# A change to a kernel

A Trainium2 kernel in raw Bass. Each change is traced through the code before it is run; then its result is given, and at the end why.

## The reference

~~~python
import numpy as np
import jax
import jax.numpy as jnp
def _softmax(x, axis=-1):
    return jax.nn.softmax(x, axis=axis)
def _gelu(x):
    return jax.nn.gelu(x, approximate=True)
def _silu(x):
    return jax.nn.silu(x)
def _sigmoid(x):
    return jax.nn.sigmoid(x)
def _layernorm(x, axis=-1, eps=1e-05):
    m = jnp.mean(x, axis=axis, keepdims=True)
    v = jnp.var(x, axis=axis, keepdims=True)
    return (x - m) / jnp.sqrt(v + eps)
def _scatter_add(tgt, idx, src, axis=0):
    return tgt.at[idx].add(src)
def _segment_sum(src, seg, n):
    return jax.ops.segment_sum(src, seg, n)
kernel_name = 'mk_rec_standalone_d1_rec_r8_1f0f46'
def setup_inputs(seed: int=0):
    np.random.seed(seed)
    _w = jnp.asarray
    def _rec_inputs():
        import jax
        import jax.numpy as jnp
        _rk = jax.random.key(seed)
        r_hist_items = -0.000161372 + 0.999968 * jax.random.normal(jax.random.fold_in(_rk, 1), (512, 200, 128), jnp.float32)
        r_hist_mask = jax.random.bernoulli(jax.random.fold_in(_rk, 2), 0.5013, (512, 200))
        r_hist_age_hours = jax.random.uniform(jax.random.fold_in(_rk, 3), (512, 200), jnp.float32, 0.0, 168)
        r_hist_popularity = jax.random.uniform(jax.random.fold_in(_rk, 4), (512, 200), jnp.float32, 0.0, 0.999999)
        return (r_hist_items, r_hist_mask, r_hist_age_hours, r_hist_popularity)
    r_hist_items, r_hist_mask, r_hist_age_hours, r_hist_popularity = _rec_inputs()
    def _L0_rec_setup():
        import jax, jax.numpy as jnp
        import numpy as np
        B, T, D = (512, 200, 128)
        K_SHORT = 5
        key = jax.random.key(seed)
        ks = jax.random.split(key, 8)
        hist_items = jax.random.normal(ks[0], (B, T, D), dtype=jnp.float32)
        hist_mask = jax.random.randint(ks[1], (B, T), 0, 2).astype(bool)
        hist_mask = hist_mask.at[:, 0].set(True)
        hist_age_hours = jax.random.uniform(ks[2], (B, T), dtype=jnp.float32) * 168.0
        hist_popularity = jax.random.uniform(ks[3], (B, T), dtype=jnp.float32)
        s = 1.0 / float(np.sqrt(D))
        Wq = jax.random.normal(ks[4], (D, D), dtype=jnp.float32) * s
        Wk = jax.random.normal(ks[5], (D, D), dtype=jnp.float32) * s
        Wv = jax.random.normal(ks[6], (D, D), dtype=jnp.float32) * s
        gate_w = jax.random.normal(ks[7], (1, 2), dtype=jnp.float32) * 0.5
        gate_b = jnp.zeros((1,), dtype=jnp.float32)
        ln_gamma = jnp.ones((D,), dtype=jnp.float32)
        ln_beta = jnp.zeros((D,), dtype=jnp.float32)
        decay_alpha = jnp.asarray(0.05, dtype=jnp.float32)
        return {'hist_items': hist_items, 'hist_mask': hist_mask, 'hist_age_hours': hist_age_hours, 'hist_popularity': hist_popularity, 'Wq': Wq, 'Wk': Wk, 'Wv': Wv, 'gate_w': gate_w, 'gate_b': gate_b, 'ln_gamma': ln_gamma, 'ln_beta': ln_beta, 'decay_alpha': decay_alpha}
    _L0_rec_all = _L0_rec_setup()
    _L0_rec_in = {k: v for k, v in _L0_rec_all.items() if k in ('Wq', 'Wk', 'Wv', 'gate_w', 'gate_b', 'ln_gamma', 'ln_beta', 'decay_alpha')}
    del _L0_rec_all
    return {'r_hist_items': r_hist_items, 'r_hist_mask': r_hist_mask, 'r_hist_age_hours': r_hist_age_hours, 'r_hist_popularity': r_hist_popularity, 'L0_rec_Wq': _L0_rec_in['Wq'], 'L0_rec_Wk': _L0_rec_in['Wk'], 'L0_rec_Wv': _L0_rec_in['Wv'], 'L0_rec_gate_w': _L0_rec_in['gate_w'], 'L0_rec_gate_b': _L0_rec_in['gate_b'], 'L0_rec_ln_gamma': _L0_rec_in['ln_gamma'], 'L0_rec_ln_beta': _L0_rec_in['ln_beta'], 'L0_rec_decay_alpha': _L0_rec_in['decay_alpha']}
def reference(r_hist_items, r_hist_mask, r_hist_age_hours, r_hist_popularity, L0_rec_Wq, L0_rec_Wk, L0_rec_Wv, L0_rec_gate_w, L0_rec_gate_b, L0_rec_ln_gamma, L0_rec_ln_beta, L0_rec_decay_alpha):
    import jax
    import jax.numpy as jnp
    def _L0_rec_ref(hist_items, hist_mask, hist_age_hours, hist_popularity, Wq, Wk, Wv, gate_w, gate_b, ln_gamma, ln_beta, decay_alpha):
        import jax, jax.numpy as jnp
        import numpy as np
        B, T, D = (512, 200, 128)
        K_SHORT = 5
        dt = hist_items.dtype
        maskf = hist_mask.astype(dt)
        alpha = jax.nn.softplus(decay_alpha) + 1e-06
        decay = jnp.exp(-alpha * hist_age_hours) * maskf
        mean_hist = (hist_items * maskf[..., None]).sum(1) / (maskf.sum(1, keepdims=True) + 1e-06)
        q = mean_hist @ Wq.T
        k = jnp.einsum('btd,ed->bte', hist_items, Wk)
        v = jnp.einsum('btd,ed->bte', hist_items, Wv)
        scale = 1.0 / float(np.sqrt(hist_items.shape[-1]))
        scores = jnp.einsum('bd,btd->bt', q, k) * scale + jnp.log(decay + 1e-12)
        scores = jnp.where(hist_mask, scores, -jnp.inf)
        attn = jax.nn.softmax(scores, axis=-1)
        long_term = jnp.einsum('bt,btd->bd', attn, v)
        cnt = jnp.maximum(hist_mask.sum(1), 1)
        K = min(K_SHORT, hist_items.shape[1])
        ar = jnp.arange(hist_items.shape[1])[None, :]
        lastk = (ar >= cnt[:, None] - K) & (ar < cnt[:, None])
        lk = lastk.astype(dt)
        denom = jnp.maximum(lk.sum(1, keepdims=True), 1.0)
        short_term = (hist_items * lk[..., None]).sum(1) / denom
        mean_pop = (hist_popularity * lk).sum(1) / denom[:, 0]
        mean_rec = (hist_age_hours * lk).sum(1) / denom[:, 0]
        ctx = jnp.stack([mean_pop, mean_rec], axis=-1)
        g = jax.nn.sigmoid(ctx @ gate_w.T + gate_b)
        user = g * short_term + (1.0 - g) * long_term
        mu = user.mean(-1, keepdims=True)
        var = user.var(-1, keepdims=True)
        return (user - mu) / jnp.sqrt(var + 1e-05) * ln_gamma + ln_beta
    y = _L0_rec_ref(r_hist_items, r_hist_mask, r_hist_age_hours, r_hist_popularity, L0_rec_Wq, L0_rec_Wk, L0_rec_Wv, L0_rec_gate_w, L0_rec_gate_b, L0_rec_ln_gamma, L0_rec_ln_beta, L0_rec_decay_alpha)
    return y
_drawn_inputs = setup_inputs
def setup_inputs(seed=0):
    import zlib
    import numpy as np
    out = dict(_drawn_inputs(seed))
    spreads = {'L0_rec_ln_gamma': (1.0, 0.2), 'L0_rec_ln_beta': (0.0, 0.1)}
    factors = {'r_hist_popularity': 64.0, 'L0_rec_gate_w': 8.0}
    for name, (base, spread) in spreads.items():
        noise = np.random.default_rng([zlib.crc32(name.encode()), seed]).standard_normal(out[name].shape)
        drawn = base * np.exp(spread * noise) if base else spread * noise
        out[name] = jnp.asarray(drawn.astype(out[name].dtype))
    for name, factor in factors.items():
        out[name] = (out[name] * factor).astype(out[name].dtype)
    return out
~~~

## The kernel

This version passes the check below. Parts that the changes do not touch are left out, as marked.

~~~python
import concourse.bass as bass
from concourse import mybir
from concourse.alu_op_type import AluOpType as ALU
from contextlib import ExitStack
F32 = mybir.dt.float32
U8 = mybir.dt.uint8
I32 = mybir.dt.int32
U32 = mybir.dt.uint32
ACT = mybir.ActivationFunctionType
AX = mybir.AxisListType
NUSER, NITEM, D = 512, 200, 128
P = 128
LAST = 5
PU = 8
ROWS = NITEM // PU
TU = P // PU
NTILE = NUSER // TU
PAIR = 2
NPAIR = NTILE // PAIR
GP = 4
NGROUP = NPAIR // GP
SLOTS = GP * PAIR
PROWS = PAIR * ROWS
CG = 4
# ... lines 25 to 37 stand in the diff
def build(nc, items, mask, age, pop, Wq, Wk, Wv, gate_w, gate_b, gamma, beta, decay_alpha, out):
    items_t = items.rearrange("u t d -> (u t d)").rearrange("(g p n) -> g p n", p=P, n=ROWS * D)
    items_rows = items.rearrange("u t d -> (u t) d")
    mask_t = mask.rearrange("u t -> (u t)").rearrange("(g p r) -> p g r", p=P, r=ROWS)
    age_t = age.rearrange("u t -> (u t)").rearrange("(g p r) -> p g r", p=P, r=ROWS)
# ... lines 43 to 45 left out
    with ctx:
        def sb(name, shape, dt=F32):
            return ctx.enter_context(nc.sbuf_tensor(name, shape, dt))
        def bank(name):
            return ctx.enter_context(nc.psum_tensor(name, [P, 512], F32))
        def sem(name):
            return ctx.enter_context(nc.semaphore(name))
        x = sb("x", [P, SLOTS, ROWS * D])
        wq, wk, wv = sb("wq", [P, D]), sb("wk", [P, D]), sb("wv", [P, D])
        wqk, wv_t = sb("wqk", [P, D]), sb("wv_t", [P, D])
        ident = sb("ident", [P, P])
        ones = sb("ones", [P, 1])
        own = sb("own", [P, TU])
        fold = sb("fold", [P, 2, TU])
        own_rows = sb("own_rows", [P, CG * 2, TU])
        gam, bet = sb("gam", [P, D]), sb("bet", [P, D])
        gw, gb, da = sb("gw", [P, 2]), sb("gb", [P, 1]), sb("da", [P, 1])
        mask_p = sb("mask_p", [P, NTILE, ROWS], U8)
        mask_f = sb("mask_f", [P, NTILE, ROWS])
        mask_u = sb("mask_u", [P, NGROUP, NITEM], U8)
        age_p = sb("age_p", [P, NTILE * ROWS])
        decay = sb("decay", [P, NTILE * ROWS])
        hide = sb("hide", [P, NTILE * ROWS])
        pop_taken, age_taken = sb("pop_taken", [P, NGROUP, LAST]), sb("age_taken", [P, NGROUP, LAST])
        pos = sb("pos", [P, NGROUP, LAST])
        valid = sb("valid", [P, NGROUP, LAST])
        pop_valid, age_valid = sb("pop_valid", [P, NGROUP, LAST]), sb("age_valid", [P, NGROUP, LAST])
        cnt_p = sb("cnt_p", [P, NTILE])
        st = sb("st", [P, 16, NGROUP])
        soft = sb("soft", [P, 8])
        stay_ = sb("stay", [P, NGROUP])
        junk_v = sb("junk_v", [P, PAIR, DOTS, D])
        first_row = sb("first_row", [P, NGROUP], U32)
        user0 = sb("user0", [P, NGROUP])
        group_row = sb("group_row", [P, 1], U32)
        taken = sb("taken", [P, LAST, D])
        lw = sb("lw", [P, NGROUP, LAST])
        short = sb("short", [P, D])
        mblk = sb("mblk", [P, 2, PAIR, ROWS, TU])
        pblk = sb("pblk", [P, 2, PAIR, ROWS, TU])
        sums = sb("sums", [P, PAIR, 2 * D])
        cnt_rows = sb("cnt_rows", [P, NTILE])
# ... lines 88 to 103 stand in the diff
        rden, long_scale = sb("rden", [P, 1]), sb("long_scale", [P, 1])
        att_t = sb("att_t", [P, P])
        user = sb("user", [P, D])
        bn = sb("bn", [P, 6])
        mv = sb("mv", [P, 2])
        vare, half, rstd = sb("vare", [P, 1]), sb("half", [P, 1]), sb("rstd", [P, 1])
# ... lines 110 to 122 stand in the diff
        last_gathered = sem("last_gathered")
        pool_setup, dve_setup, act_setup = sem("pool_setup"), sem("dve_setup"), sem("act_setup")
# ... lines 125 to 130 stand in the diff
        mask_ready = sem("mask_ready")
        mblk_ready = sem("mblk_ready")
        sum_done, sum_copied = sem("sum_done"), sem("sum_copied")
# ... lines 134 to 152 stand in the diff
            for k in range(first, GP):
                step(0, k)
            with eng.Fori(1, groups) as g:
                for k in range(GP):
                    step(g, k)
            for s in range(groups * GP, last_step + 1):
                step(s // GP, s % GP)
        def has(s, back, n=NPAIR):
            return not isinstance(s, int) or 0 <= s - back < n
        def rows(i, a, b):
            return x[:, i, a * D:b * D].rearrange("p (r d) -> p r d", d=D)
        @block.sync
        def _(sp):
            def store(q):
                sp.wait_ge(y_ready, q + 1)
                sp.dma_start(out[bass.ds(q * P, P), :], y[:, bass.ds(q, 1), :].rearrange("p q d -> p (q d)")
                             ).then_inc(y_stored, 16)
            def load(s, k, t):
                i = k * PAIR + t
                sp.dma_start(x[:, i, :], items_t[bass.ds(s * PAIR + t, 1), :, :].rearrange("g p n -> (g p) n")
                             ).then_inc(x_loaded[i], 16)
            def step(g, k):
                s = g * GP + k
                for t in range(PAIR):
                    if has(s, GP):
                        sp.wait_ge(wx_done, (s - GP) * PAIR + t + 1)
                    load(s, k, t)
            sp.dma_start(mask_p[:, :, :], mask_t).then_inc(ld_mask_p, 16)
            for dst, src in ((wq, Wq), (wk, Wk), (wv, Wv)):
                sp.dma_start(dst[:, :], src).then_inc(ld_weights, 16)
            sp.dma_start(mask_u[:, :, :], mask_n).then_inc(ld_mask_u, 16)
            load(0, 0, 0)
            sp.dma_start(gw[:, :], gate_w.broadcast_to([P, 2])).then_inc(ld_small, 16)
            for dst, src in ((da, decay_alpha), (gb, gate_b), (gam, gamma), (bet, beta)):
                sp.dma_start(dst[:, :], src.unsqueeze(0).broadcast_to([P, src.shape[0]])).then_inc(ld_small, 16)
            load(0, 0, 1)
            sp.dma_start(age_p[:, :].rearrange("p (g r) -> p g r", r=ROWS), age_t).then_inc(ld_age_p, 16)
            load(1, 1, 0)
            sp.wait_ge(last_gathered, 2 * NGROUP * 16)
            load(1, 1, 1)
            steps(sp, step, NPAIR - 1, first=2)
            for q in range(NGROUP):
                store(q)
            sp.wait_ge(y_stored, 16 * NGROUP)
        @block.gpsimd
        def _(pool):
            made = [0]
            def link(ins):
                made[0] += 1
                ins.then_inc(pool_setup, 1)
                pool.wait_ge(pool_setup, made[0])
            def select(ap, op, pattern, base, mult, fill):
                link(nc.gpsimd.affine_select(out=ap, in_=ap, compare_op=op, fill=fill, base=base,
                                             pattern=pattern, channel_multiplier=mult))
            def build_mblk(s, k):
                for t in range(PAIR):
                    if has(s, 2):
                        pool.wait_ge(sum_done, (s - 2) * PAIR + t + 1)
                    m = mask_f[:, bass.ds(s * PAIR + t, 1), :].rearrange("p g r -> p (g r)")
                    nc.gpsimd.tensor_tensor(mblk[:, k % 2, t, :, :], own[:, :].unsqueeze(1).broadcast_to([P, ROWS, TU]),
# ... lines 213 to 229 stand in the diff
                                            query[:, k % 2, t, :].unsqueeze(1).broadcast_to([P, b - a, D]),
                                            ALU.mult).then_inc(gprod_ready, 1)
            def inverse_deviation(q):
                pool.wait_ge(var_ready, q + 1)
                nc.gpsimd.tensor_tensor(rstd[:, :], vare[:, :], half[:, :], ALU.pow).then_inc(rstd_ready, 1)
            link(nc.gpsimd.memset(own[:, :], 1.0))
            select(own[:, :], ALU.is_ge, [[-PU, TU]], 0, 1, 0.0)
            select(own[:, :], ALU.is_ge, [[PU, TU]], PU - 1, -1, 0.0)
            link(nc.gpsimd.memset(ident[:, :], 0.0))
            select(ident[:, :], ALU.not_equal, [[-1, P]], 0, 1, 1.0)
            link(nc.gpsimd.iota(user0[:, :], [[NITEM * P, NGROUP]], base=0, channel_multiplier=NITEM,
                                allow_small_or_imprecise_dtypes=True))
            link(nc.gpsimd.iota(pos[:, :, :], [[0, NGROUP], [1, LAST]], base=0, channel_multiplier=0,
                                allow_small_or_imprecise_dtypes=True))
            link(nc.gpsimd.tensor_copy(own_rows[:, :, :], own[:, :].unsqueeze(1).broadcast_to([P, CG * 2, TU])))
            pool.wait_ge(mask_ready, 1)
            build_mblk(0, 0)
            link(nc.gpsimd.memset(fold[:, :, :].rearrange("p a u -> p (a u)"), 0.0))
            for c in range(CG):
                select(fold[:, :, :], ALU.not_equal, [[-TU, 2], [-1, TU]], -32 * c, 1, 1.0)
            link(nc.gpsimd.memset(ones[:, :], 1.0))
            link(nc.gpsimd.memset(half[:, :], -0.5))
            def gather(g):
                if has(g, 1):
                    pool.wait_ge(short_part, g * LAST)
                nc.gpsimd.tensor_copy(group_row[:, :], first_row[:, bass.ds(g, 1)]).then_inc(row_copied, 1)
                pool.wait_ge(row_copied, g + 1)
                pool.sem_inc(pool_passed, 1)
                nc.gpsimd.indirect_dma_start(
                    out=taken[:, :, :].rearrange("p i d -> p (i d)"), out_offset=None, in_=items_rows,
                    in_offset=bass.IndirectOffsetOnAxis(ap=group_row[:, :], axis=0)).then_inc(gathered, 16)
            def step(g, k):
                s = g * GP + k
                if has(s, 1):
                    products(s - 1, k - 1, 1)
# ... lines 265 to 268 left out
                if has(s, 0):
                    products(s, k, 0)
                if k == 0 and has(s, 0):
                    gather(g)
                if k == 3 and has(g, 1, NGROUP):
                    inverse_deviation(g - 1)
            pool.wait_ge(rows_ready, 1)
            for q in range(NGROUP):
                for dst, src in ((pop_taken, pop_rows), (age_taken, age_rows)):
                    nc.gpsimd.indirect_dma_start(
                        out=dst[:, q, :], out_offset=None, in_=src,
                        in_offset=bass.IndirectOffsetOnAxis(ap=first_row[:, q:q + 1], axis=0)).then_inc(last_gathered, 16)
            steps(pool, step, NPAIR + 3, groups=NGROUP - 1)
            assert made[0] == POOL_CONSTANTS
        @block.tensor
        def _(pe):
            def sum_rows(dst, blk, i, k, t, ms=range(NPROD)):
                for m in ms:
                    n = min(2, ROWS - 2 * m)
                    c = 32 * (m % CG)
                    ins = nc.tensor.matmul(dst[c:c + n * TU, 0:n * D],
                                           blk[:, k % 2, t, 2 * m:2 * m + n, :].rearrange("p r u -> p (r u)"),
                                           x[:, i + t, 2 * m * D:(2 * m + n) * D],
                                           start=(m < CG), stop=(m >= NPROD - CG))
# ... lines 293 to 307 stand in the diff
                    pe.wait_ge(wx_copied, s * PAIR + t + 1)
                    for rr in range(2):
                        ins = nc.tensor.matmul(ps_group[:, c + t * TU:c + (t + 1) * TU], src[:, t, rr * D:(rr + 1) * D],
                                               fold[:, rr, :], start=(rr == 0), stop=(rr == 1))
                return ins
            def masked_sums(s, g, k, t):
# ... lines 314 to 317 left out
                sum_rows(ps_sum[t], mblk, k * PAIR, k, t).then_inc(sum_done, 1)
            def weighted_sums(s, k, t, ms=range(NPROD)):
                if ms[0] == 0:
                    pe.wait_ge(pblk_ready, s * PAIR + t + 1)
                    if has(s, 1):
                        pe.wait_ge(wx_copied, (s - 1) * PAIR + t + 1)
# ... lines 324 to 346 stand in the diff
                        fold_rows(s - 3, PUSERS * ((k - 3) % GP), wx).then_inc(wx_folded, 1)
                    if has(s, back):
                        weighted_sums(s - back, k - back, u, range(CUT_SUMS))
                    if has(s, 0):
# ... lines 351 to 358 stand in the diff
                        weighted_sums(s - back, k - back, u, range(CUT_MEAN, NPROD))
                    if t == 0 and k == 2 and has(g, 1, NGROUP):
                        pe.wait_ge(wsum_ready, g)
                        nc.tensor.matmul(ps_fin[:, 0:1], wsum_blk[:, :, :].rearrange("p t u -> p (t u)"), ones[:, :],
                                         start=True, stop=True).then_inc(den_done, 1)
                    if t == 0 and k == 3 and has(g, 1, NGROUP):
# ... lines 365 to 369 left out
            nc.tensor.matmul(ps_fin[:, 0:D], wq[:, :], wk[:, :], start=True, stop=True)
            nc.tensor.transpose(ps_fin[:, 128:256], wv[:, :], ident[:, :]).then_inc(wqk_done, 1)
# ... lines 372 to 374 left out
            nc.tensor.matmul(ps_fin[:, 0:NTILE], own_rows[:, :, :].rearrange("p c u -> p (c u)"), cnt_p[:, :],
                             start=True, stop=True).then_inc(cnt_spread, 1)
# ... lines 377 to 395 stand in the diff
                    act.wait_ge(mean_done, (s - 1) * PAIR + t + 1)
                nc.scalar.activation(sums[:, t, :], ps_sum[t][:, 0:2 * D], ACT.Copy,
                                     scale=rcnt_rows[:, bass.ds(s * PAIR + t, 1)]).then_inc(sum_copied, 1)
            def copy_weighted(s, t):
                if t == 0 and has(s, 1):
                    act.wait_ge(wx_folded, s)
                act.wait_ge(wx_done, s * PAIR + t + 1)
# ... lines 403 to 459 stand in the diff
            nc.scalar.activation(soft[:, 3:4], soft[:, 2:3], ACT.Ln).then_inc(sp_ln, 1)
            act.wait_ge(rcnt_rows_ready, 1)
            step(0, 0)
# ... lines 463 to 468 stand in the diff
            steps(act, step, NPAIR + 2, first=2)
        @block.vector
        def _(dve):
            made = [0]
            def link(ins):
                made[0] += 1
                ins.then_inc(dve_setup, 1)
                dve.wait_ge(dve_setup, made[0])
            V = nc.vector
            CNT, LOW, FIRST, DEN, RDEN, SPOP, SAGE, T0, T1, Z, ZNEG, ZABS, EZNEG, EZABS, GATE, GDIV = (
                st[:, n, :] for n in range(16))
            def setup_early():
                dve.wait_ge(ld_mask_p, 16)
                V.tensor_copy(mask_f[:, :, :], mask_p[:, :, :]).then_inc(mask_ready, 1)
                V.tensor_reduce(cnt_p[:, :], mask_p[:, :, :], AX.X, ALU.add).then_inc(cnt_ready, 1)
                dve.wait_ge(ld_mask_u, 16)
                link(V.tensor_reduce(CNT, mask_u[:, :, :], AX.X, ALU.add))
                link(V.tensor_scalar(CNT, CNT, 1.0, None, ALU.max))
                link(V.tensor_scalar(LOW, CNT, -float(LAST), None, ALU.add))
                link(V.tensor_scalar(FIRST, LOW, 0.0, None, ALU.max))
                dve.wait_ge(pool_setup, POOL_IOTA)
                V.tensor_tensor(first_row[:, :], FIRST, user0[:, :], ALU.add).then_inc(rows_ready, 1)
                dve.wait_ge(wqk_done, 1)
                V.tensor_scalar(wqk[:, :], ps_fin[:, 0:D], SCALE, None, ALU.mult).then_inc(wqk_ready, 1)
                V.tensor_copy(wv_t[:, :], ps_fin[:, 128:256]).then_inc(wqk_ready, 1)
                dve.wait_ge(cnt_spread, 1)
                link(V.tensor_scalar(cnt_rows[:, :], ps_fin[:, 0:NTILE], 1e-6, None, ALU.add))
                V.reciprocal(rcnt_rows[:, :], cnt_rows[:, :]).then_inc(rcnt_rows_ready, 1)
            def setup_decay():
                dve.wait_ge(ld_small, 80)
                V.scalar_tensor_tensor(out=soft[:, 0:1], in0=da[:, :], scalar=-1.0, in1=da[:, :],
                                       op0=ALU.mult, op1=ALU.min).then_inc(sp_exp_in, 1)
                dve.wait_ge(sp_exp, 1)
                V.tensor_scalar(soft[:, 2:3], soft[:, 1:2], 1.0, None, ALU.add).then_inc(sp_ln_in, 1)
                dve.wait_ge(sp_ln, 1)
                link(V.scalar_tensor_tensor(out=soft[:, 4:5], in0=da[:, :], scalar=0.0, in1=soft[:, 3:4],
                                            op0=ALU.max, op1=ALU.add))
                V.tensor_scalar(soft[:, 5:6], soft[:, 4:5], 1e-6, -1.0, ALU.add, ALU.mult).then_inc(alpha_ready, 1)
            def setup_hide():
# ... lines 508 to 518 stand in the diff
                link(V.tensor_tensor(pos[:, :, :], pos[:, :, :], FIRST.unsqueeze(2).broadcast_to([P, NGROUP, LAST]), ALU.add))
                link(V.tensor_tensor(valid[:, :, :], pos[:, :, :], CNT.unsqueeze(2).broadcast_to([P, NGROUP, LAST]),
                                     ALU.is_lt))
                dve.wait_ge(last_gathered, 2 * NGROUP * 16)
                for src, kept_, total in ((pop_taken, pop_valid, SPOP), (age_taken, age_valid, SAGE)):
                    link(V.tensor_tensor(kept_[:, :, :], src[:, :, :], valid[:, :, :], ALU.mult))
                    link(V.tensor_reduce(total, kept_[:, :, :], AX.X, ALU.add))
                link(V.tensor_scalar(T0, SPOP, gw[:, 0:1], None, ALU.mult))
                link(V.scalar_tensor_tensor(out=T1, in0=SAGE, scalar=gw[:, 1:2], in1=T0, op0=ALU.mult, op1=ALU.add))
                link(V.tensor_tensor(T0, T1, RDEN, ALU.mult))
                link(V.tensor_scalar(Z, T0, gb[:, 0:1], None, ALU.add))
                link(V.tensor_scalar(ZNEG, Z, 0.0, None, ALU.min))
                V.scalar_tensor_tensor(out=ZABS, in0=Z, scalar=-1.0, in1=Z, op0=ALU.mult, op1=ALU.min
                                       ).then_inc(gate_in, 1)
            def setup_last_weights():
                dve.wait_ge(gate_exp, 1)
                link(V.tensor_scalar(T0, EZABS, 1.0, None, ALU.add))
                link(V.reciprocal(T1, T0))
                link(V.tensor_tensor(GATE, EZNEG, T1, ALU.mult))
                link(V.tensor_scalar(stay_[:, :], GATE, -1.0, 1.0, ALU.mult, ALU.add))
                link(V.tensor_tensor(GDIV, GATE, RDEN, ALU.mult))
                link(V.tensor_tensor(lw[:, :, :], valid[:, :, :], GDIV.unsqueeze(2).broadcast_to([P, NGROUP, LAST]),
                                     ALU.mult))
            def short_term(g, i):
                w = lw[:, bass.ds(g, 1), i]
                if i == 0:
                    dve.wait_ge(gathered, g * 16 + 16)
                    ins = V.tensor_scalar(short[:, :], taken[:, i, :], w, None, ALU.mult)
                else:
                    dve.wait_ge(short_part, g * LAST + i)
# ... lines 549 to 597 stand in the diff
            def finish_scales(g):
                dve.wait_ge(den_done, g)
                V.reciprocal(rden[:, :], ps_fin[:, 0:1]).then_inc(rden_ready, 1)
                dve.wait_ge(rden_ready, g)
                V.tensor_tensor(long_scale[:, :], rden[:, :], stay_[:, bass.ds(g - 1, 1)], ALU.mult
                                ).then_inc(scale_ready, 1)
            def finish_att(g):
                dve.wait_ge(wx_folded, g * GP)
                V.tensor_copy(att_t[:, :], ps_group[:, 0:P]).then_inc(att_t_ready, 1)
            def finish_user(g):
                dve.wait_ge(long_done, g)
                dve.wait_ge(short_part, g * LAST)
                dve.wait_ge(scale_ready, g)
                V.scalar_tensor_tensor(out=user[:, :], in0=ps_fin[:, 256:384], scalar=long_scale[:, :],
                                       in1=short[:, :], op0=ALU.mult, op1=ALU.add).then_inc(user_ready, 1)
# ... lines 613 to 615 left out
            def finish_moments(g):
                dve.wait_ge(bn_ready, g)
                dve.sem_inc(dve_passed, 1)
                V.bn_aggr(mv[:, :], bn[:, :]).then_inc(mv_ready, 1)
            def finish_variance(g):
                dve.wait_ge(mv_ready, g)
                V.tensor_scalar(vare[:, :], mv[:, 1:2], 1e-5, None, ALU.add).then_inc(var_ready, 1)
            def finish_centre(g):
                dve.wait_ge(mv_ready, g)
                V.scalar_tensor_tensor(out=centred[:, :], in0=user[:, :], scalar=mv[:, 0:1], in1=gam[:, :],
                                       op0=ALU.subtract, op1=ALU.mult).then_inc(centred_ready, 1)
            def finish_scale(g):
                dve.wait_ge(rstd_ready, g)
                dve.wait_ge(centred_ready, g)
                V.scalar_tensor_tensor(out=y[:, bass.ds(g - 1, 1), :].rearrange("p q d -> p (q d)"), in0=centred[:, :],
                                       scalar=rstd[:, :], in1=bet[:, :], op0=ALU.mult, op1=ALU.add
                                       ).then_inc(y_ready, 1)
# ... lines 633 to 656 stand in the diff
                        finish_user, finish_stats, finish_moments, finish_variance, finish_centre, finish_scale)))
# ... lines 658 to 674 stand in the diff
            setup_hide()
            step(0, 1)
# ... lines 677 to 680 left out
def kernel(**inputs):
# ... lines 682 to 692 left out
    out = nc.dram_tensor("out_dram", (NUSER, D), F32, kind="ExternalOutput").ap()
# ... lines 694 to 696 left out
~~~

## The check

Each version is built for the chip and then run in the instruction-level simulator with its race detector on. The run must end, and the outputs must be finite and agree with the reference within bounds. A version can fail by a data race, a semaphore race, a deadlock, NaN or inf, wrong values, a read of memory that it has not written, or a refusal by the build. The simulator fills memory that was never written with NaN and refuses most reads of bytes that still belong to an earlier tile.

## Change 1, to the kernel above

~~~diff
--- before.py
+++ after.py
@@ -25,13 +25,14 @@
 PUSERS = PAIR * TU
 NPROD = (ROWS + 1) // 2
 CUT_SUMS, CUT_MEAN = 5, 10
-KEPT_AT, USER_MAX_AT, WEIGHTS_AT = 8, 13, 12
-BIG = 3.0e38
+MEAN_AT = 2 * D
+KEPT_AT = 9
+BIG, TO_INF, TINY = 3.0e38, 10.0, 1e-12
+Q32 = 32
 SCALE = float(D) ** -0.5
-DOTS = 15
-VPROD = 4
-GPROD = ROWS - DOTS - VPROD
-GCHUNKS = ((0, GPROD // 2), (GPROD // 2, GPROD))
+DOTS = 18
+GPROD = ROWS - DOTS
+GCHUNKS = ((0, 4), (4, GPROD))
 POOL_IDENT = 5
 POOL_IOTA = 7
 POOL_CONSTANTS = 15
@@ -88,16 +89,13 @@
         rcnt_rows = sb("rcnt_rows", [P, NTILE])
         mean_p = sb("mean_p", [P, PAIR, TU, PU])
         query = sb("query", [P, 2, PAIR, D])
-        vprod = sb("vprod", [P, PAIR, VPROD * D])
         gprod = sb("gprod", [P, PAIR, GPROD * D])
         score = sb("score", [P, 2, PAIR, ROWS])
         kept = sb("kept", [P, PROWS])
-        pmax = sb("pmax", [P, PAIR])
-        umax = sb("umax", [PAIR, TU])
-        nmax = sb("nmax", [PAIR, P])
-        nmax_p = sb("nmax_p", [P, PAIR])
+        pmax, pmax_t = sb("pmax", [P, Q32]), sb("pmax_t", [P, Q32])
+        numax = sb("numax", [P, Q32 // PU])
+        nmax_p = sb("nmax_p", [P, Q32])
         ex = sb("ex", [P, PAIR, ROWS])
-        wts = sb("wts", [P, PAIR, ROWS])
         wsum = sb("wsum", [P, GP * PAIR])
         wsum_blk = sb("wsum_blk", [P, GP * PAIR, TU])
         wx = sb("wx", [P, PAIR, 2 * D])
@@ -110,13 +108,12 @@
         centred = sb("centred", [P, D])
         y = sb("y", [P, NGROUP, D])
         ps_sum = bank("ps_sum0"), bank("ps_sum1")
-        ps_chain = bank("ps_chain")
-        ps_max = bank("ps_max")
+        ps_query = bank("ps_query0"), bank("ps_query1")
         ps_wx = bank("ps_wx0"), bank("ps_wx1")
         ps_group = bank("ps_group")
         ps_fin = bank("ps_fin")
-        c_mean = ps_chain[:, 256:256 + TU]
-        c_query = ps_chain[:, 0:D]
+        c_mean = tuple(b[:, MEAN_AT:MEAN_AT + TU] for b in ps_sum)
+        c_query = tuple(b[:, 0:D] for b in ps_query)
         x_loaded = [sem(f"x_loaded{i}") for i in range(SLOTS)]
         ld_weights, ld_mask_p = sem("ld_weights"), sem("ld_mask_p")
         ld_mask_u, ld_age_p, ld_small = sem("ld_mask_u"), sem("ld_age_p"), sem("ld_small")
@@ -125,6 +122,7 @@
         wqk_done, wqk_ready = sem("wqk_done"), sem("wqk_ready")
         sp_exp_in, sp_exp, sp_ln_in, sp_ln, alpha_ready, decay_exp = (
             sem("sp_exp_in"), sem("sp_exp"), sem("sp_ln_in"), sem("sp_ln"), sem("alpha_ready"), sem("decay_exp"))
+        decay_floored, decay_ln = sem("decay_floored"), sem("decay_ln")
         gate_in, gate_exp, rows_ready = sem("gate_in"), sem("gate_exp"), sem("rows_ready")
         short_part = sem("short_part")
         row_copied, gathered = sem("row_copied"), sem("gathered")
@@ -134,19 +132,18 @@
         cnt_ready, cnt_spread, rcnt_rows_ready = sem("cnt_ready"), sem("cnt_spread"), sem("rcnt_rows_ready")
         mean_done, mean_copied = sem("mean_done"), sem("mean_copied")
         query_done, query_ready = sem("query_done"), sem("query_ready")
-        vprod_ready, gprod_ready = sem("vprod_ready"), sem("gprod_ready")
-        dots_done, vsums_done, gsums_done = sem("dots_done"), sem("vsums_done"), sem("gsums_done")
+        gprod_ready = sem("gprod_ready")
+        dots_done, gsums_done = sem("dots_done"), sem("gsums_done")
         kept_ready, pmax_ready, pmax_turned = sem("kept_ready"), sem("pmax_ready"), sem("pmax_turned")
-        umax_ready, nmax_ready, nmax_turned = sem("umax_ready"), sem("nmax_ready"), sem("nmax_turned")
-        nmax_copied = sem("nmax_copied")
-        exp_done, wts_ready, pblk_ready = sem("exp_done"), sem("wts_ready"), sem("pblk_ready")
+        numax_ready, nmax_ready = sem("numax_ready"), sem("nmax_ready")
+        exp_done, pblk_ready = sem("exp_done"), sem("pblk_ready")
         wx_done, wx_copied, wx_folded = sem("wx_done"), sem("wx_copied"), sem("wx_folded")
         wsum_ready, den_done, rden_ready, scale_ready = (
             sem("wsum_ready"), sem("den_done"), sem("rden_ready"), sem("scale_ready"))
         att_t_ready, long_done = sem("att_t_ready"), sem("long_done")
         user_ready, bn_ready, mv_ready, var_ready = sem("user_ready"), sem("bn_ready"), sem("mv_ready"), sem("var_ready")
         rstd_ready, centred_ready, y_ready = sem("rstd_ready"), sem("centred_ready"), sem("y_ready")
-        pe_passed, pool_passed, dve_passed = sem("pe_passed"), sem("pool_passed"), sem("dve_passed")
+        pool_passed, dve_passed = sem("pool_passed"), sem("dve_passed")
         y_stored = sem("y_stored")
         block = ctx.enter_context(nc.Block())
         def steps(eng, step, last_step, first=0, groups=NGROUP):
@@ -213,17 +210,17 @@
                                             m.unsqueeze(2).broadcast_to([P, ROWS, TU]), ALU.mult).then_inc(mblk_ready, 1)
             def build_pblk(s, k):
                 for t in range(PAIR):
-                    pool.wait_ge(wts_ready, s * PAIR + t + 1)
+                    pool.wait_ge(exp_done, s * PAIR + t + 1)
                     if has(s, 2):
                         pool.wait_ge(wx_done, (s - 2) * PAIR + t + 1)
                     nc.gpsimd.tensor_tensor(pblk[:, k % 2, t, :, :], own[:, :].unsqueeze(1).broadcast_to([P, ROWS, TU]),
-                                            wts[:, t, :].unsqueeze(2).broadcast_to([P, ROWS, TU]), ALU.mult
+                                            ex[:, t, :].unsqueeze(2).broadcast_to([P, ROWS, TU]), ALU.mult
                                             ).then_inc(pblk_ready, 1)
             def products(s, k, t):
                 pool.wait_ge(query_ready, s * PAIR + t + 1)
                 if has(s, 1):
                     pool.wait_ge(gsums_done, (s - 1) * PAIR + t + 1)
-                r0 = DOTS + VPROD
+                r0 = DOTS
                 for a, b in GCHUNKS:
                     nc.gpsimd.tensor_tensor(gprod[:, t, a * D:b * D].rearrange("p (r d) -> p r d", d=D),
                                             rows((k % GP) * PAIR + t, r0 + a, r0 + b),
@@ -293,15 +290,15 @@
                 return ins
             def make_mean(s, t):
                 pe.wait_ge(sum_copied, s * PAIR + t + 1)
-                if t > 0 or has(s, 1):
-                    pe.wait_ge(query_ready, s * PAIR + t)
                 for rr in range(2):
-                    ins = nc.tensor.matmul(c_mean, sums[:, t, rr * D:(rr + 1) * D], fold[:, rr, :],
+                    ins = nc.tensor.matmul(c_mean[t], sums[:, t, rr * D:(rr + 1) * D], fold[:, rr, :],
                                            start=(rr == 0), stop=(rr == 1))
                 ins.then_inc(mean_done, 1)
             def make_query(s, t):
                 pe.wait_ge(mean_copied, s * PAIR + t + 1)
-                nc.tensor.matmul(c_query, mean_p[:, t, :, :].rearrange("p u c -> p (u c)"), wqk[:, :],
+                if has(s, 1):
+                    pe.wait_ge(dots_done, (s - 1) * PAIR + t + 1)
+                nc.tensor.matmul(c_query[t], mean_p[:, t, :, :].rearrange("p u c -> p (u c)"), wqk[:, :],
                                  start=True, stop=True).then_inc(query_done, 1)
             def fold_rows(s, c, src):
                 for t in range(PAIR):
@@ -324,23 +321,12 @@
                 ins = sum_rows(ps_wx[t], pblk, (k % GP) * PAIR, k, t, ms)
                 if ms[-1] == NPROD - 1:
                     ins.then_inc(wx_done, 1)
-            def turn_max(s):
-                pe.wait_ge(pmax_ready, s + 1)
-                if has(s, 1):
-                    pe.wait_ge(exp_done, s)
-                nc.tensor.transpose(ps_max[0:PAIR, 0:P], pmax[:, :], ident[:, :]).then_inc(pmax_turned, 1)
-            def turn_user_max(s):
-                pe.wait_ge(nmax_ready, s + 1)
-                pe.sem_inc(pe_passed, 1)
-                nc.tensor.transpose(ps_max[:, P:P + PAIR], nmax[:, :], ident[0:PAIR, 0:PAIR]).then_inc(nmax_turned, 1)
             def step(g, k):
                 s = g * GP + k
                 for t in range(PAIR):
                     back, u = (3, 1) if t == 0 else (2, 0)
                     if has(s, 0):
                         masked_sums(s, g, k, t)
-                    if t == 0 and has(s, 2):
-                        turn_user_max(s - 2)
                     if t == 1 and has(s, 3):
                         if k == 3 and has(g, 1):
                             pe.wait_ge(att_t_ready, g)
@@ -351,8 +337,6 @@
                         make_mean(s, t)
                     if has(s, back):
                         weighted_sums(s - back, k - back, u, range(CUT_SUMS, CUT_MEAN))
-                    if t == 1 and has(s, 1):
-                        turn_max(s - 1)
                     if has(s, 0):
                         make_query(s, t)
                     if has(s, back):
@@ -377,19 +361,16 @@
             steps(pe, step, NPAIR + 3)
         @block.scalar
         def _(act):
-            def sum_products(s, k, t, which, a, b):
-                prod, r0, n = (vprod, DOTS, VPROD) if which == "v" else (gprod, DOTS + VPROD, GPROD)
-                if which == "v" and a == 0:
-                    act.wait_ge(vprod_ready, s * PAIR + t + 1)
-                    if has(s, 2):
-                        act.wait_ge(kept_ready, s - 1)
-                if which == "g":
-                    act.wait_ge(gprod_ready, (s * PAIR + t) * len(GCHUNKS) + (1 if b <= GCHUNKS[0][1] else 2))
+            def sum_products(s, k, t, a, b):
+                if a == 0 and has(s, 2):
+                    act.wait_ge(kept_ready, s - 1)
+                act.wait_ge(gprod_ready, (s * PAIR + t) * len(GCHUNKS) + (1 if b <= GCHUNKS[0][1] else 2))
                 for r in range(a, b):
-                    src = prod[:, t, r * D:(r + 1) * D]
-                    ins = nc.scalar.activation(src, src, ACT.Copy, accum_out=score[:, k % 2, t, r0 + r:r0 + r + 1])
-                if b == n:
-                    ins.then_inc(vsums_done if which == "v" else gsums_done, 1)
+                    src = gprod[:, t, r * D:(r + 1) * D]
+                    ins = nc.scalar.activation(src, src, ACT.Copy,
+                                               accum_out=score[:, k % 2, t, DOTS + r:DOTS + r + 1])
+                if b == GPROD:
+                    ins.then_inc(gsums_done, 1)
             def copy_sums(s, t):
                 act.wait_ge(sum_done, s * PAIR + t + 1)
                 if has(s, 1):
@@ -403,57 +384,51 @@
                 nc.scalar.activation(wx[:, t, :], ps_wx[t][:, 0:2 * D], ACT.Copy).then_inc(wx_copied, 1)
             def copy_mean(s, t):
                 act.wait_ge(mean_done, s * PAIR + t + 1)
-                nc.scalar.activation(mean_p[:, t, :, :], c_mean.unsqueeze(2).broadcast_to([P, TU, PU]), ACT.Copy
+                nc.scalar.activation(mean_p[:, t, :, :], c_mean[t].unsqueeze(2).broadcast_to([P, TU, PU]), ACT.Copy
                                      ).then_inc(mean_copied, 1)
             def copy_query(s, k, t):
                 act.wait_ge(query_done, s * PAIR + t + 1)
                 if has(s, 2):
-                    act.wait_ge(dots_done, (s - 2) * PAIR + t + 1)
                     act.wait_ge(gprod_ready, ((s - 2) * PAIR + t + 1) * len(GCHUNKS))
-                nc.scalar.activation(query[:, k % 2, t, :], c_query, ACT.Copy).then_inc(query_ready, 1)
-            def exponentials(s):
-                act.wait_ge(nmax_turned, s + 1)
-                nc.scalar.activation(nmax_p[:, :], ps_max[:, P:P + PAIR], ACT.Copy).then_inc(nmax_copied, 1)
-                act.wait_ge(nmax_copied, s + 1)
+                nc.scalar.activation(query[:, k % 2, t, :], c_query[t], ACT.Copy).then_inc(query_ready, 1)
+            def exponentials(s, k):
+                act.wait_ge(nmax_ready, s + 1)
+                if has(s, 1):
+                    act.wait_ge(pblk_ready, s * PAIR)
                 for t in range(PAIR):
-                    ins = nc.scalar.activation(ex[:, t, :], kept[:, t * ROWS:(t + 1) * ROWS], ACT.Exp,
-                                               bias=nmax_p[:, t:t + 1])
-                ins.then_inc(exp_done, 1)
+                    i = (k % GP) * PAIR + t
+                    nc.scalar.activation(ex[:, t, :], kept[:, t * ROWS:(t + 1) * ROWS], ACT.Exp, bias=nmax_p[:, t:t + 1],
+                                         accum_out=wsum[:, i:i + 1]).then_inc(exp_done, 1)
             def step(g, k):
                 s = g * GP + k
                 if has(s, 0):
                     copy_sums(s, 0)
-                if has(s, 2) and not has(s, 0):
-                    exponentials(s - 2)
-                if has(s, 1):
-                    sum_products(s - 1, k - 1, 1, "v", 0, 2)
+                if has(s, 1):
+                    sum_products(s - 1, k - 1, 1, 0, 2)
                 if has(s, 0):
                     copy_mean(s, 0)
-                if has(s, 2) and has(s, 0):
-                    exponentials(s - 2)
-                if has(s, 1):
-                    sum_products(s - 1, k - 1, 1, "v", 2, VPROD)
+                if has(s, 2):
+                    if k == 2 and has(g, 1, NGROUP):
+                        act.wait_ge(wsum_ready, g)
+                    exponentials(s - 2, k - 2)
+                if has(s, 1):
+                    sum_products(s - 1, k - 1, 1, 2, GCHUNKS[0][1])
                 if has(s, 0):
                     copy_query(s, k, 0)
-                if has(s, 3) and not has(s, 0):
+                if has(s, 1):
+                    sum_products(s - 1, k - 1, 1, GCHUNKS[0][1], GPROD)
+                if has(s, 3):
                     copy_weighted(s - 3, 1)
-                if has(s, 1):
-                    sum_products(s - 1, k - 1, 1, "g", 0, GCHUNKS[0][1])
-                if has(s, 3) and has(s, 0):
-                    copy_weighted(s - 3, 1)
-                if has(s, 1):
-                    sum_products(s - 1, k - 1, 1, "g", GCHUNKS[0][1], GPROD)
                 if has(s, 0):
                     copy_sums(s, 1)
-                    sum_products(s, k, 0, "v", 0, 2)
+                    sum_products(s, k, 0, 0, 2)
                     copy_mean(s, 1)
-                    sum_products(s, k, 0, "v", 2, VPROD)
+                    sum_products(s, k, 0, 2, GCHUNKS[0][1])
                     copy_query(s, k, 1)
-                    sum_products(s, k, 0, "g", 0, GCHUNKS[0][1])
+                    sum_products(s, k, 0, GCHUNKS[0][1], GPROD)
                 if has(s, 2):
                     copy_weighted(s - 2, 0)
-                if has(s, 0):
-                    sum_products(s, k, 0, "g", GCHUNKS[0][1], GPROD)
+            nc.scalar.preload_act_table_set("natural_log_exp_and_others")
             act.wait_ge(sp_exp_in, 1)
             nc.scalar.activation(soft[:, 1:2], soft[:, 0:1], ACT.Exp).then_inc(sp_exp, 1)
             act.wait_ge(sp_ln_in, 1)
@@ -463,6 +438,8 @@
             act.wait_ge(alpha_ready, 1)
             act.wait_ge(ld_age_p, 16)
             nc.scalar.activation(decay[:, :], age_p[:, :], ACT.Exp, scale=soft[:, 5:6]).then_inc(decay_exp, 1)
+            act.wait_ge(decay_floored, 1)
+            nc.scalar.activation(decay[:, :], decay[:, :], ACT.Ln).then_inc(decay_ln, 1)
             step(0, 1)
             act.wait_ge(gate_in, 1)
             nc.scalar.activation(st[:, 12:14, :], st[:, 10:12, :], ACT.Exp).then_inc(gate_exp, 1)
@@ -508,11 +485,13 @@
                 dve.wait_ge(mask_ready, 1)
                 mp = mask_f[:, :, :].rearrange("p g r -> p (g r)")
                 link(V.tensor_scalar(hide[:, :], mp, -1.0, BIG, ALU.add, ALU.mult))
-            def setup_masked_decay():
-                mp = mask_f[:, :, :].rearrange("p g r -> p (g r)")
+            def setup_decay_floor():
                 dve.wait_ge(decay_exp, 1)
-                link(V.scalar_tensor_tensor(out=decay[:, :], in0=decay[:, :], scalar=1e-12, in1=mp,
-                                            op0=ALU.add, op1=ALU.mult))
+                V.tensor_scalar(decay[:, :], decay[:, :], TINY, None, ALU.add).then_inc(decay_floored, 1)
+            def setup_log_decay():
+                dve.wait_ge(decay_ln, 1)
+                link(V.scalar_tensor_tensor(out=hide[:, :], in0=hide[:, :], scalar=TO_INF, in1=decay[:, :],
+                                            op0=ALU.mult, op1=ALU.add))
             def setup_gate():
                 link(V.tensor_scalar(DEN, CNT, float(LAST), None, ALU.min))
                 link(V.reciprocal(RDEN, DEN))
@@ -549,49 +528,39 @@
                     ins = V.scalar_tensor_tensor(out=short[:, :], in0=taken[:, i, :], scalar=w, in1=short[:, :],
                                                  op0=ALU.mult, op1=ALU.add)
                 ins.then_inc(short_part, 1)
-            def mask_and_max(s, k):
-                dve.wait_ge(vsums_done, s * PAIR + PAIR)
+            def mask_scores(s, k):
                 dve.wait_ge(gsums_done, s * PAIR + PAIR)
                 dve.wait_ge(dots_done, s * PAIR + PAIR)
+                if has(s, 1):
+                    dve.wait_ge(exp_done, s * PAIR)
                 V.tensor_tensor(kept[:, :], score[:, k % 2, :, :].rearrange("p t r -> p (t r)"),
                                 hide[:, bass.ds(s * PROWS, PROWS)], ALU.add).then_inc(kept_ready, 1)
+            def partition_max(s):
                 dve.wait_ge(kept_ready, s + 1)
-                V.tensor_reduce(pmax[:, :], kept[:, :].rearrange("p (t r) -> p t r", t=PAIR), AX.X, ALU.max
+                V.tensor_reduce(pmax[:, 0:PAIR], kept[:, :].rearrange("p (t r) -> p t r", t=PAIR), AX.X, ALU.max
                                 ).then_inc(pmax_ready, 1)
+            def turn_max(s):
+                dve.wait_ge(pmax_ready, s + 1)
+                V.transpose(pmax_t[:, :], pmax[:, :]).then_inc(pmax_turned, 1)
             def user_max(s):
                 dve.wait_ge(pmax_turned, s + 1)
-                V.tensor_reduce(umax[:, :], ps_max[0:PAIR, 0:P].rearrange("t (u c) -> t u c", c=PU), AX.X, ALU.max
-                                ).then_inc(umax_ready, 1)
-                dve.wait_ge(umax_ready, s + 1)
-                V.tensor_scalar(nmax[:, :].rearrange("t (u c) -> t u c", c=PU),
-                                umax[:, :].unsqueeze(2).broadcast_to([PAIR, TU, PU]), -1.0, None, ALU.mult
-                                ).then_inc(nmax_ready, 1)
-            def weights(s, k):
-                dve.wait_ge(exp_done, s + 1)
-                if has(s, 1):
-                    dve.wait_ge(pblk_ready, s * PAIR)
-                for t in range(PAIR):
-                    i = (k % GP) * PAIR + t
-                    V.scalar_tensor_tensor(out=wts[:, t, :], in0=ex[:, t, :], scalar=1.0,
-                                           in1=decay[:, bass.ds(s * PROWS + t * ROWS, ROWS)],
-                                           op0=ALU.mult, op1=ALU.mult, accum_out=wsum[:, i:i + 1]).then_inc(wts_ready, 1)
+                V.tensor_reduce(numax[:, :], pmax_t[:, :].rearrange("p (u c) -> p u c", c=PU), AX.X, ALU.max, negate=True
+                                ).then_inc(numax_ready, 1)
+            def turn_user_max(s):
+                dve.wait_ge(numax_ready, s + 1)
+                V.transpose(nmax_p[:, :].rearrange("p (u c) -> p u c", c=PU),
+                            numax[:, :].unsqueeze(2).broadcast_to([P, Q32 // PU, PU])).then_inc(nmax_ready, 1)
             def lay_out_sums(s):
-                dve.wait_ge(wts_ready, (s - 1) * PAIR)
+                dve.wait_ge(exp_done, (s - 1) * PAIR)
                 V.tensor_tensor(wsum_blk[:, :, :], own[:, :].unsqueeze(1).broadcast_to([P, GP * PAIR, TU]),
                                 wsum[:, :].unsqueeze(2).broadcast_to([P, GP * PAIR, TU]), ALU.mult
                                 ).then_inc(wsum_ready, 1)
-            def products(s, k, t):
-                dve.wait_ge(query_ready, s * PAIR + t + 1)
-                if has(s, 1):
-                    dve.wait_ge(vsums_done, (s - 1) * PAIR + t + 1)
-                V.tensor_tensor(vprod[:, t, :].rearrange("p (r d) -> p r d", d=D),
-                                rows((k % GP) * PAIR + t, DOTS, DOTS + VPROD),
-                                query[:, k % 2, t, :].unsqueeze(1).broadcast_to([P, VPROD, D]),
-                                ALU.mult).then_inc(vprod_ready, 1)
             def dots(s, k, t, a, b):
+                if a == 0:
+                    dve.wait_ge(query_ready, s * PAIR + t + 1)
                 for r in range(a, b):
                     ins = V.scalar_tensor_tensor(out=junk_v[:, t, r, :], in0=x[:, (k % GP) * PAIR + t, r * D:(r + 1) * D],
-                                                 scalar=1.0, in1=query[:, k % 2, t, :], op0=ALU.mult, op1=ALU.mult,
+                                                 scalar=1.0, in1=c_query[t], op0=ALU.mult, op1=ALU.mult,
                                                  accum_out=score[:, k % 2, t, r:r + 1])
                 if a < b == DOTS:
                     ins.then_inc(dots_done, 1)
@@ -633,24 +602,17 @@
             def step(g, k):
                 s = g * GP + k
                 fin = has(g, 1, NGROUP)
-                if has(s, 1):
-                    products(s - 1, k - 1, 1)
                 for i in range(DOTS):
-                    if i == (WEIGHTS_AT if has(s, 0) else 7) and has(s, 2):
-                        if k == 2 and fin:
-                            dve.wait_ge(wsum_ready, g)
-                        weights(s - 2, k - 2)
-                    if i == WEIGHTS_AT + 1 and k == 1 and fin:
+                    if i == DOTS - 2 and k == 1 and fin:
                         lay_out_sums(s)
                     if 2 < i < 3 + LAST and k == 0 and fin and has(s, 0):
                         short_term(g - 1, i - 3)
                     if has(s, 1):
                         dots(s - 1, k - 1, 1, i, i + 1)
                 if k == 1 and not fin:
-                    setup_masked_decay()
+                    setup_decay_floor()
                     setup_gate()
-                if has(s, 0):
-                    products(s, k, 0)
+                    setup_log_decay()
                 parts = {}
                 if k == 3 and fin:
                     parts = dict(zip((6, 7, 8, 9, 10, 12), (
@@ -658,17 +620,25 @@
                 if k == 2 and fin:
                     parts = {3: finish_scales, 11: finish_att}
                 for i in range(DOTS):
-                    if i == KEPT_AT and has(s, 1):
-                        mask_and_max(s - 1, k - 1)
-                    if i == USER_MAX_AT and has(s, 1):
-                        user_max(s - 1)
-                        if not has(s, 0) and fin and k == 0:
-                            for j in range(LAST):
-                                short_term(g - 1, j)
+                    if has(s, 1):
+                        if i == KEPT_AT:
+                            mask_scores(s - 1, k - 1)
+                        if i == KEPT_AT + 2:
+                            partition_max(s - 1)
+                        if i == KEPT_AT + 4:
+                            turn_max(s - 1)
+                        if i == KEPT_AT + 6:
+                            user_max(s - 1)
+                        if i == KEPT_AT + 8:
+                            turn_user_max(s - 1)
+                            if not has(s, 0) and fin and k == 0:
+                                for j in range(LAST):
+                                    short_term(g - 1, j)
                     if i in parts:
                         parts[i](g)
                     if has(s, 0):
                         dots(s, k, 0, i, i + 1)
+            V.memset(pmax[:, :], 0.0)
             setup_early()
             setup_decay()
             step(0, 0)
~~~

### Trace

1. Hunks in order.
 - Constants: `DOTS` 15→18, `VPROD` gone, `GPROD` 6→7, `GCHUNKS` ((0,4),(4,7)), `MEAN_AT` 256, `KEPT_AT` 9, and new `TO_INF`, `TINY`, `Q32`.
 - SBUF: `vprod`, `wts`, `umax`, `nmax` go; `pmax`, `pmax_t`, `nmax_p` are [P,32], `numax` is [P,4].
 - PSUM: `ps_chain` and `ps_max` go, two `ps_query` banks come, and `c_mean[t]` sits in `ps_sum[t]`.
 - Semaphores: `decay_floored`, `decay_ln`, `numax_ready` added; the `vprod`, `vsums`, `wts` and PE-turn ones removed.
 - Pool: `build_pblk` reads `ex`; products start at row 18.
 - PE: `make_mean` loses a wait, `make_query` gains `dots_done`, two turns are removed.
 - ACT: `sum_products`, `exponentials` with `accum_out`, new order, table preload, Ln of decay.
 - DVE: log-decay setup, five-part max chain, dots from PSUM, new step order, memset of `pmax`.

2. Space. `junk_v` grows 3072 bytes and `gprod` 1024; `vprod` frees 4096. The small buffers free 200+64+512+8+8 = 792 and add 128+128+16+128 = 400. SBUF shrinks. Banks are 2+2+2+1+1 = 8, which is exactly what exists.

3. Does the mean sharing `ps_sum[t]` collide or destroy sums? `make_mean(s,t)` waits `sum_copied` s*2+t+1, so ACT has left the bank and the sums are dead. Its start clears written bits over the bank, which the Trainium skill's PSUM page describes; no sum group is open then. Between it and `make_query(s,t)` the PE writes only `ps_wx` banks. `make_query` waits `mean_copied` s*2+t+1, and `masked_sums(s+1,t)` comes later on the PE, so ACT's read of the mean is finished. `pe.wait_ge(mean_copied, ...)` closes this even without the omitted lines 314 to 317.

4. `ps_query[t]`. PE writes, ACT copies, DVE dots read. The dots wait `query_ready` s*2+t+1 at a==0, so ACT's copy is over before DVE enters the bank. The next write waits `dots_done` (s-1)*2+t+1. DVE's order is (0,0); (0,1),(1,0); (1,1),(2,0), so the counts 1,2,3,... match. One input is PSUM and the other SBUF, so only one PSUM tensor is read. `query` in SBUF now has Pool as its only reader, held by `gprod_ready` ((s-2)*2+t+1)*2.

5. `gprod` chunks. ACT calls are 0–2, 2–4 and 4–7. The first two wait 2n+1 with b≤4, the last waits 2n+2. Scores land in 18..24, dots in 0..17: 25 in all. `gsums_done` is incremented once at b==7, in order (s-1,1),(s,0). Score reuse: a==0 waits `kept_ready` s-1, set by `mask_scores(s-2)`. DVE's own dots of s follow `mask_scores(s-2)` and its `kept_ready` wait.

6. Max chain. `pmax[:,0:2]` holds two tile maxima; columns 2..31 come from the memset. After the 32×32 block transpose, row 32b+t column j holds the maximum of partition 32b+j for tile t. Reducing eights gives `numax[32b+t, j//8]` negated. Broadcasting by 8 and transposing puts it at `nmax_p[32b+j, t]`. Partition 32b+j belongs to user (32b+j)//8, so the value is right. The block-only transpose named in the skill's Vector page suffices, since groups of eight do not cross 32.

7. Is the memset ordered, having no `then_inc`? DVE is strict FIFO, and `setup_early` links follow it: their increments belong to later DVE instructions and DVE waits on them. Each chain link has its own wait. `numax` and `nmax_p` reuse for s: `mask_scores(s)` waits `exp_done` s*2, which needs `nmax_ready` s, hence the last transpose and both exponentials of s-1 are over. That wait covers `kept` as well.

8. `ex` and `wsum`. `exponentials(s)` waits `pblk_ready` s*2, so Pool has read both old tiles. Pool waits `exp_done` s*2+t+1, incremented per tile. `wsum`: `lay_out_sums` at step 4g+1 waits `exp_done` 8g, i.e. pairs through 4g-1. ACT at step 4g+2 waits `wsum_ready` g before writing column 0. At g=4, `exponentials` stops at step 17 with 32 increments, equal to 16*2.

9. Can the waits cycle? Middle step s=5: DVE runs dots (4,1) to i=15, then waits `exp_done` 8, made by ACT in step 5 after `copy_mean(5,0)`. PE's `make_query(5,0)` needs `dots_done` 9, set in DVE step 4; `make_mean(5,0)` needs only ACT. ACT's exponentials of 3 need `nmax_ready` 4, from DVE step 4 at i=17, which is below 18. ACT's first g sum needs Pool products (4,1), the first thing in Pool's step. PE at t=1 folds pair 2 after `copy_weighted(2,1)`, which ACT issues before `copy_sums(5,1)`. PE's `make_query(5,1)` needs `dots_done` 10, and DVE passes its lay-out wait once ACT exponentiates. No circle. Pool lines 265 to 268 are left out, so the exact place of `build_pblk` is unseen.
 Step 6: DVE waits `wx_folded` 4 at i=11; PE reaches that fold with dots of (5,0) and (5,1) finished or not needed.

10. First trip. ACT does step(0,0), the decay Exp, then waits `decay_floored`. DVE in step(0,1) runs dots (0,1), needing only `query_ready` 2 from ACT step 0, then floors. ACT takes Ln and goes on; DVE does `setup_gate` and waits `decay_ln`, before `mask_scores(0)`. Ends: step 16 performs `mask_scores(15)`, needing `gsums_done` 32 from ACT step 16.

11. Values. Kept rows get score + ln(decay+1e-12), as in the reference. Masked rows: -3e38*10 overflows to -inf, plus a finite log. Does NaN arise? For unmasked rows hide is 0 times 10, finite. Exp sees -inf plus a finite negated maximum; the skill's ScalarE page gives exp(−∞)=0. NaN needs a user with 200 masked items, which a half-probability mask does not produce; the reference would be NaN there as well. Intermediate -inf is deliberate. Only a simulator that refused inf in SBUF would stop it, and nothing printed shows that beyond finite outputs.

12. `x` slot release waits `wx_done` of s-4, which follows exp, max, `kept`, and so all dots and g sums. Closed. The legality of `negate=True`, the 3-D transpose pattern and `preload_act_table_set` rests on the builder; the Trainium skill does not say.

13. No fault was found. The riskiest new access is the mean inside the sum bank, closed by `pe.wait_ge(mean_copied, s * PAIR + t + 1)`. The next is the DVE's PSUM read of the query, closed by the `dots_done` wait. What remains is the intentional -inf in `hide` and `kept`, and builder acceptance. The forecast is a pass.

Verdict before the run: it passes the check (chance of passing: 76 in 100).

### Result

The version produced NaN or inf.

~~~text
NonfiniteError: hide has 3174 nonfinite elements, 49.59375%
~~~

## Trying a fix

Step 11 finds it: -3e38*10 overflows to -inf, and a simulator refusing inf would stop it. The message's 49.59375% makes 3174 of 6400 elements, 128 by `PROWS` = 50, one pair's `hide` slice in `mask_scores`. The repair drops `TO_INF`, so masked `hide` and `kept` entries stay finite near -3e38.

~~~diff
--- before.py
+++ after.py
@@ -28,5 +28,5 @@
 MEAN_AT = 2 * D
 KEPT_AT = 9
-BIG, TO_INF, TINY = 3.0e38, 10.0, 1e-12
+BIG, TINY = 3.0e38, 1e-12
 Q32 = 32
 SCALE = float(D) ** -0.5
@@ -491,5 +491,5 @@
             def setup_log_decay():
                 dve.wait_ge(decay_ln, 1)
-                link(V.scalar_tensor_tensor(out=hide[:, :], in0=hide[:, :], scalar=TO_INF, in1=decay[:, :],
+                link(V.scalar_tensor_tensor(out=hide[:, :], in0=hide[:, :], scalar=1.0, in1=decay[:, :],
                                             op0=ALU.mult, op1=ALU.add))
             def setup_gate():
~~~

With `scalar=1.0`, masked `hide` stays -3e38 plus a small logarithm, inside the fp32 range, and adding a score leaves `kept` finite. Unmasked rows keep their logarithm, and `Exp` still gives zero for masked ones. No count, wait or buffer changes. The remaining risk is that the run stopped early: the max chain from `partition_max` to `turn_user_max`, and `exponentials`, may hide a second fault. A pass is likely. Chance of passing: 82 in 100.

The patched version passed the check.

The run confirms that finite masking passes this check and that the max chain hid no second fault here. It was not run on a chip. The patch cures the fault and adds no order. It gives up the change's -inf: a user with every item masked would get equal weights, not NaN. The printed code shows no other place that makes an infinity.

## Why change 1 failed

The rule comes from the check's list: it names "NaN or inf" as a failure apart from the sentence on outputs, and the message shows that an intermediate counts, even one that the exponential would turn into 0.

The old kernel wrote the same −3e38 but never scaled it; decay entered by multiplication after the exponential, so no log had to be added to the mask.

On a chip (not run) the objection is likely the checker's alone: the Trainium skill's ScalarE page gives `exp` of −Inf as 0, and a user with an unmasked item has a finite maximum.

The trace in hindsight. Step 11 reached the cause and let it go. It wrote "Only a simulator that refused inf in SBUF would stop it, and nothing printed shows that beyond finite outputs", but the printed "NaN or inf" is not limited to outputs. Calling the infinity "deliberate" did not answer whether the check allows it.

Of step 7's two reasons for the order of `V.memset(pmax[:, :], 0.0)`, "DVE is strict FIFO" does not suffice alone. The memset has no increment, and the Trainium skill's Vector page says that the DRAIN does not make a same-engine read after write safe. Its other reason, the `setup_early` links, is the stronger: many Vector instructions, some of them waited for, stand between the memset and the transpose; that page reports that one intervening Vector instruction removed the stale read it measured. The patched version passed with the memset unlinked, so this check does not flag it.

The step 2 and step 9 counts hold on recount.

To carry over. When a change scales or adds to a masking constant, multiply it out against the fp32 limit. If the check forbids inf on the way, an infinity that the exponential would turn into 0 still fails.
